# FFN tail: how the last token tile is scaled by the sub-norm weight, quantised, transposed and fed to the down projection

A Trainium2 kernel in raw Bass, reviewed for correctness before it was run.

## The reference

~~~python
import numpy as np
import jax
import jax.numpy as jnp
def _softmax(x, axis=-1):
    return jax.nn.softmax(x, axis=axis)
def _gelu(x):
    return jax.nn.gelu(x, approximate=True)
def _silu(x):
    return jax.nn.silu(x)
def _sigmoid(x):
    return jax.nn.sigmoid(x)
def _layernorm(x, axis=-1, eps=1e-05):
    m = jnp.mean(x, axis=axis, keepdims=True)
    v = jnp.var(x, axis=axis, keepdims=True)
    return (x - m) / jnp.sqrt(v + eps)
def _scatter_add(tgt, idx, src, axis=0):
    return tgt.at[idx].add(src)
def _segment_sum(src, seg, n):
    return jax.ops.segment_sum(src, seg, n)
kernel_name = 'mk_xattn_ffn_d1_seqx_r4_d64875'
def setup_inputs(seed: int=0):
    np.random.seed(seed)
    _w = jnp.asarray
    def _rec_inputs():
        import jax
        import jax.numpy as jnp
        _rk = jax.random.key(seed)
        x = -0.000125 + 0.9999 * jax.random.normal(jax.random.fold_in(_rk, 1), (8, 256, 512), jnp.float32)
        _lenS = 256 - jax.random.randint(jax.random.fold_in(_rk, 7), (8,), 0, max(1, 256 // 4) + 1, jnp.int32)
        _lenS2 = 256 - jax.random.randint(jax.random.fold_in(_rk, 8), (8,), 0, max(1, 256 // 4) + 1, jnp.int32)
        _ctx_2048P = jax.random.normal(jax.random.fold_in(_rk, 11), (8, 16, 512), jnp.float32)
        _ctx_2048c = jax.random.dirichlet(jax.random.fold_in(_rk, 511), 0.3 * jnp.ones((16,), jnp.float32), (8, 256))
        _ctx_2048t = jnp.einsum('bsk,bkd->bsd', _ctx_2048c, _ctx_2048P)
        _ctx_2048t = _ctx_2048t * jax.lax.rsqrt(jnp.mean(jnp.square(_ctx_2048t)) + 1e-12) * 0.953939
        ctx_2048 = -1.52775e-05 + 0.999936 * (_ctx_2048t + 0.3 * jax.random.normal(jax.random.fold_in(_rk, 611), (8, 256, 512), jnp.float32))
        _validS = jnp.arange(256)[None, :] < _lenS[:, None]
        _validS2 = jnp.arange(256)[None, :] < _lenS2[:, None]
        _causal = jnp.tril(jnp.ones((256, 256), dtype=bool))
        mask_BxS2_ff1 = jnp.where(jnp.ones((8, 256), dtype=bool), 1.0, 0.0).astype(jnp.float32)
        return (x, ctx_2048, mask_BxS2_ff1)
    x, ctx_2048, mask_BxS2_ff1 = _rec_inputs()
    def _L0_xattn_setup():
        import jax, jax.numpy as jnp
        import numpy as np
        H = 512
        NH = 16
        HD = H // NH
        FD = 64
        key = jax.random.key(seed)
        ks = jax.random.split(key, 12)
        B, S = (4, 1024)
        s = 1.0 / np.sqrt(H)
        sf = 1.0 / np.sqrt(HD)
        return {'query': jax.random.normal(ks[0], (B, S, H), jnp.float32), 'key': jax.random.normal(ks[1], (B, S, H), jnp.float32), 'value': jax.random.normal(ks[2], (B, S, H), jnp.float32), 'attention_mask': jnp.ones((B, S), jnp.float32), 'Wq': jax.random.normal(ks[3], (H, H), jnp.float32) * s, 'bq': jnp.zeros((H,), jnp.float32), 'Wk': jax.random.normal(ks[4], (H, H), jnp.float32) * s, 'bk': jnp.zeros((H,), jnp.float32), 'Wv': jax.random.normal(ks[5], (H, H), jnp.float32) * s, 'bv': jnp.zeros((H,), jnp.float32), 'Wqf': jax.random.normal(ks[6], (FD, HD), jnp.float32) * sf, 'Wkf': jax.random.normal(ks[7], (FD, HD), jnp.float32) * sf, 'Wo': jax.random.normal(ks[8], (H, H), jnp.float32) * s, 'bo': jnp.zeros((H,), jnp.float32)}
    _L0_xattn_all = _L0_xattn_setup()
    _L0_xattn_in = {k: v for k, v in _L0_xattn_all.items() if k in ('Wq', 'bq', 'Wk', 'bk', 'Wv', 'bv', 'Wqf', 'Wkf', 'Wo', 'bo')}
    del _L0_xattn_all
    def _L0_ffn_setup():
        import jax, jax.numpy as jnp
        import numpy as np
        EPS = 1e-05
        LN_EPS = 1e-06
        def activation_quant(x):
            scale = 127.0 / jnp.clip(jnp.max(jnp.abs(x), axis=-1, keepdims=True), EPS, None)
            return jnp.clip(jnp.round(x * scale), -128.0, 127.0) / scale
        def weight_quant(w):
            scale = 1.0 / jnp.clip(jnp.mean(jnp.abs(w)), EPS, None)
            return jnp.clip(jnp.round(w * scale), -1.0, 1.0) / scale
        def bit_linear(x, w):
            xq = x + jax.lax.stop_gradient(activation_quant(x) - x)
            wq = w + jax.lax.stop_gradient(weight_quant(w) - w)
            return jnp.einsum('bsh,oh->bso', xq, wq)
        def subln(x, g):
            var = jnp.mean(jnp.square(x), axis=-1, keepdims=True)
            return x * jax.lax.rsqrt(var + LN_EPS) * g
        key = jax.random.key(seed)
        k1, k2, k3, k4 = jax.random.split(key, 4)
        H, I = (512, 2048)
        B, S = (4, 512)
        return {'x': jax.random.normal(k1, (B, S, H), dtype=jnp.float32), 'w_gate': jax.random.normal(k2, (I, H), dtype=jnp.float32) * 0.02, 'w_up': jax.random.normal(k3, (I, H), dtype=jnp.float32) * 0.02, 'w_down': jax.random.normal(k4, (H, I), dtype=jnp.float32) * 0.02, 'subln_weight': jnp.ones((I,), dtype=jnp.float32)}
    _L0_ffn_all = _L0_ffn_setup()
    _L0_ffn_in = {k: v for k, v in _L0_ffn_all.items() if k in ('w_gate', 'w_up', 'w_down', 'subln_weight')}
    del _L0_ffn_all
    return {'x': x, 'ctx_2048': ctx_2048, 'mask_BxS2_ff1': mask_BxS2_ff1, 'L0_xattn_Wq': _L0_xattn_in['Wq'], 'L0_xattn_bq': _L0_xattn_in['bq'], 'L0_xattn_Wk': _L0_xattn_in['Wk'], 'L0_xattn_bk': _L0_xattn_in['bk'], 'L0_xattn_Wv': _L0_xattn_in['Wv'], 'L0_xattn_bv': _L0_xattn_in['bv'], 'L0_xattn_Wqf': _L0_xattn_in['Wqf'], 'L0_xattn_Wkf': _L0_xattn_in['Wkf'], 'L0_xattn_Wo': _L0_xattn_in['Wo'], 'L0_xattn_bo': _L0_xattn_in['bo'], 'L0_ffn_w_gate': _L0_ffn_in['w_gate'], 'L0_ffn_w_up': _L0_ffn_in['w_up'], 'L0_ffn_w_down': _L0_ffn_in['w_down'], 'L0_ffn_subln_weight': _L0_ffn_in['subln_weight']}
def reference(x, ctx_2048, mask_BxS2_ff1, L0_xattn_Wq, L0_xattn_bq, L0_xattn_Wk, L0_xattn_bk, L0_xattn_Wv, L0_xattn_bv, L0_xattn_Wqf, L0_xattn_Wkf, L0_xattn_Wo, L0_xattn_bo, L0_ffn_w_gate, L0_ffn_w_up, L0_ffn_w_down, L0_ffn_subln_weight):
    import jax
    import jax.numpy as jnp
    def _L0_xattn_ref(query, key, value, attention_mask, Wq, bq, Wk, bk, Wv, bv, Wqf, Wkf, Wo, bo):
        import jax, jax.numpy as jnp
        import numpy as np
        H = 512
        NH = 16
        HD = H // NH
        FD = 64
        B, Sq, _ = query.shape
        Sk = key.shape[1]
        def heads(x, W, b, S):
            return (x @ W.T + b).reshape(B, S, NH, HD).transpose(0, 2, 1, 3)
        q = heads(query, Wq, bq, Sq)
        k = heads(key, Wk, bk, Sk)
        v = heads(value, Wv, bv, Sk)
        q_prime = jax.nn.relu(jnp.einsum('bhnd,fd->bhnf', q, Wqf))
        k_prime = jax.nn.relu(jnp.einsum('bhnd,fd->bhnf', k, Wkf))
        k_prime = k_prime * attention_mask[:, None, :, None]
        kv = jnp.einsum('bhnf,bhne->bhfe', k_prime, v)
        qkv = jnp.einsum('bhmf,bhfe->bhme', q_prime, kv)
        k_sum = jnp.sum(k_prime, axis=2)
        qk_sum = jnp.einsum('bhmf,bhf->bhm', q_prime, k_sum)[..., None]
        out = qkv / (qk_sum + 1e-08)
        out = out.transpose(0, 2, 1, 3).reshape(B, Sq, H)
        return out @ Wo.T + bo
    def _L0_ffn_ref(x, w_gate, w_up, w_down, subln_weight):
        import jax, jax.numpy as jnp
        import numpy as np
        EPS = 1e-05
        LN_EPS = 1e-06
        def activation_quant(x):
            scale = 127.0 / jnp.clip(jnp.max(jnp.abs(x), axis=-1, keepdims=True), EPS, None)
            return jnp.clip(jnp.round(x * scale), -128.0, 127.0) / scale
        def weight_quant(w):
            scale = 1.0 / jnp.clip(jnp.mean(jnp.abs(w)), EPS, None)
            return jnp.clip(jnp.round(w * scale), -1.0, 1.0) / scale
        def bit_linear(x, w):
            xq = x + jax.lax.stop_gradient(activation_quant(x) - x)
            wq = w + jax.lax.stop_gradient(weight_quant(w) - w)
            return jnp.einsum('bsh,oh->bso', xq, wq)
        def subln(x, g):
            var = jnp.mean(jnp.square(x), axis=-1, keepdims=True)
            return x * jax.lax.rsqrt(var + LN_EPS) * g
        gate = bit_linear(x, w_gate)
        up = bit_linear(x, w_up)
        activated = up * jnp.square(jax.nn.relu(gate))
        activated = subln(activated, subln_weight)
        return bit_linear(activated, w_down)
    x = x + _L0_xattn_ref(_layernorm(x, axis=-1), ctx_2048, ctx_2048, mask_BxS2_ff1, L0_xattn_Wq, L0_xattn_bq, L0_xattn_Wk, L0_xattn_bk, L0_xattn_Wv, L0_xattn_bv, L0_xattn_Wqf, L0_xattn_Wkf, L0_xattn_Wo, L0_xattn_bo)
    x = x + _L0_ffn_ref(_layernorm(x, axis=-1), L0_ffn_w_gate, L0_ffn_w_up, L0_ffn_w_down, L0_ffn_subln_weight)
    return x
_drawn_inputs = setup_inputs
def setup_inputs(seed=0):
    import zlib
    import numpy as np
    out = dict(_drawn_inputs(seed))
    spreads = {'L0_xattn_bq': (0.0, 0.502),
     'L0_xattn_bk': (0.0, 0.502),
     'L0_xattn_bv': (0.0, 0.1),
     'L0_xattn_bo': (0.0, 0.1),
     'L0_ffn_subln_weight': (1.0, 0.2)}
    factors = {}
    for name, (base, spread) in spreads.items():
        noise = np.random.default_rng([zlib.crc32(name.encode()), seed]).standard_normal(out[name].shape)
        drawn = base * np.exp(spread * noise) if base else spread * noise
        out[name] = jnp.asarray(drawn.astype(out[name].dtype))
    for name, factor in factors.items():
        out[name] = (out[name] * factor).astype(out[name].dtype)
    return out
~~~

## The kernel before

This version passed the check below.

Parts that the change does not touch are left out, as marked.

~~~python
from contextlib import ExitStack
import concourse.bass as bass
from concourse import mybir
F32 = mybir.dt.float32
F16 = mybir.dt.float16
BF16 = mybir.dt.bfloat16
I16 = mybir.dt.int16
I16 = mybir.dt.int16
I8 = mybir.dt.int8
ALU = mybir.AluOpType
ACT = mybir.ActivationFunctionType
AX_X = mybir.AxisListType.X
RADD = bass.bass_isa.ReduceOp.add
P = 128
B, S, H = 8, 256, 512
NH, HD, FD, FF = 16, 32, 64, 2048
T = B * S
NT = T // P
GT = 4
G = NT // GT
GN = GT * P
BPG = GN // S
TPB = S // P
KC = H // P
PAIRS = NH // 2
FK = FF // P
NC = 3 * KC
ROUND = 1.5 * 2.0 ** 23
CW = FF // 2
NCH = NC * FF // CW
CPM = NCH // 3
KVW = 2 * HD + 2
XT = 3
STATS2_AT = range(3, 9)
LARGEST2_AT, SCALE2_AT, QUANTISE2_AT, CUBES2_AT = 9, 10, (10, 11), 11
NB = FF // 512
PAIRED = 3
EARLY = 12
LAG = 3
HALVED = NT - 2
QUAD = P // HD
W_SCALE = 16.0
F_SCALE = 4.0
KV_DOWN = 2.0 ** -8
DEN_SCALE = W_SCALE * F_SCALE * 4.0
LN_EPS, SUB_EPS, CLIP_EPS, DEN_EPS = 1e-5, 1e-6, 1e-5, 1e-8
def units(text):
    return [(u[0], int(u[1:])) for u in text.split()]
TURNS = [
    units(
        "F0 F1 F2 F3 F4 F5 F6 F7 Q0 Q1 S0 S1 S2 S3 "
        "R0 R1 R2 R3 Q2 Q3 K0 V0 R4 R5 R6 R7 K1 K2 "
        "N0 N1 K3 N2 N3 N4 N5 V1 V2 W0 N6 N7 V3 "),
    units(
        "F0 F1 F2 F3 O0 F4 F5 O1 F6 F7 S0 S1 Q0 Q1 "
        "Q2 O2 R0 R1 R2 R3 K0 V0 Q3 S2 S3 K1 R4 R5 "
        "R6 R7 O3 K2 V1 N0 N1 N2 N3 N4 N5 V2 K3 V3 "
        "N6 N7 W0 "),
    units(
# ... lines 60 to 69 left out
LAST_BANKS = {"O1": 4, "R0": 0, "R1": 1, "R2": 2, "R3": 3, "O2": 5, "R4": 0, "R5": 1, "R6": 6, "R7": 7,
              "O3": 4, "N0": 0, "N1": 1, "N2": 6, "N3": 7, "N4": 6, "N5": 7, "N6": 6, "N7": 7,
              "P0": 6, "P1": 7, "P2": 6, "P3": 7}
ACT_AFTER = [
# ... lines 74 to 141 left out
DVE_AFTER = [
# ... lines 143 to 181 left out
DVE_LATER = {14: (("quant2", 1),), 18: (("cubes2",),)}
STAGES = {
# ... lines 184 to 194 left out
PER = {s: sum(1 for u in TURNS[1] if u[0] == s) for s in STAGES}
OWN = [s for s in STAGES if s != "G"]
# ... lines 197 to 224 left out
BANK, BEFORE = lay_out()
class Chain:
    def __init__(self, eng, sem):
        self.eng, self.sem, self.base, self.turn, self.per, self.n = eng, sem, 0, None, 0, 0
    def start(self, turn=None, per=0, turns=1):
        self.turn, self.per, self.n, self.turns = turn, per, 0, turns
    def end(self):
        assert self.turn is None or self.n == self.per, (self.n, self.per)
        self.base += self.n * self.turns
    def __call__(self, instruction):
# ... lines 235 to 237 left out
        if self.turn is not None:
            at = self.turn * self.per + at
        self.eng.wait_ge(self.sem, at)
def layer_kernel(nc, x, ctxT, maskT, wqT, wkT, wvT, woT, wqfT, wkfT, bqT, bkT, bv, bo, wffn, sublnw, out):
    with ExitStack() as top:
        def keep(name, shape, dt=F32):
            return top.enter_context(nc.sbuf_tensor(name, shape, dt))
        ps = top.enter_context(nc.psum_tensor("ps", [P, 8, 512], F32))
# ... lines 246 to 254 left out
        xqb_ok = top.enter_context(nc.semaphore("xqb_ok"))
        xqT_in = [top.enter_context(nc.semaphore(f"xqT_in_{k}")) for k in range(XT)]
        ln2 = SecondLN(keep, lambda name: top.enter_context(nc.semaphore(name)), xs, xq, xmax)
        layer(nc, ps, xs, tern, area, ln2, wmean, x, ctxT, maskT, wqT, wkT, wvT, woT, wqfT, wkfT,
              bqT, bkT, bv, bo, wffn, xq, xqb, xqT, xqb_ok, xqT_in, xmax, sublnw, out)
def layer(nc, ps, xs, tern, area, ln2, wmean, x, ctxT, maskT, wqT, wkT, wvT, woT, wqfT, wkfT,
          bqT, bkT, bv, bo, wffn, xq, xqb, xqT, xqb_ok, xqT_in, xmax, sublnw, out):
    with ExitStack() as ctx:
        def sb(name, shape, dt=F32):
            return ctx.enter_context(nc.sbuf_tensor(name, shape, dt))
        def sem(name):
            return ctx.enter_context(nc.semaphore(name))
# ... lines 267 to 316 left out
        RAW = NC * FF // 2 // CW
# ... lines 318 to 373 left out
        SUM_ORDER = ((0, 1, 2, 3, 4, 5, 6, 7), (1, 3, 5, 7, 0, 2, 4, 6), (4, 5, 6, 7, 0, 1, 2, 3))
# ... lines 375 to 380 left out
        HALF = FF // 2
# ... lines 382 to 385 left out
        relu2 = qkT[:, :, :, :].rearrange("p k c n -> p (k c n)").bitcast(F32).rearrange("p (k n) -> p k n", k=R2)
        acts = (w32[:, FF:2 * FF], fh[:, :].bitcast(F32))
        actg = (v16[:, :, :, :, :].rearrange("p k t a n -> p (k t a n)").bitcast(F32)[:, 0:FF], fl[:, :].bitcast(F32))
        aq = [b.rearrange("p k n -> p (k n)").bitcast(BF16) for b in (xn2[:, :, :], o2[:, :, :])]
        aqT = [b.bitcast(BF16).rearrange("p c (k n) -> p (c k) n", n=P) for b in (
            ctxh[:, :, :], ctxl[:, :, :], xT[:, 0:KC, :])]
        res = o32
        cube = sb("cube", [P, NT])
        cube2 = sb("cube2", [P, NT])
        down_scale = sb("down_scale", [P, 1])
        k3 = sb("k3", [P, 1])
        ssq, fsd, top = sb("ssq", [P, NT]), sb("sdf", [P, NT]), sb("top", [P, NT])
        qs, dq = sb("qs", [P, NT]), sb("dq", [P, NT])
        amax = sb("amax", [P, NT, 2])
        mx, inv = sb("mx", [P, 1]), sb("inv", [P, 1])
        var, nt, frstd = sb("var", [P, 2]), sb("nt", [P, 2]), sb("rstdf", [P, 2])
        eps = sb("eps", [P, 1])
        subln_in = sem("subln_in")
        G_filled, U_filled, relu_ok, relu2_ok = sem("G_filled"), sem("U_filled"), sem("relu_ok"), sem("relu2_ok")
        acts_ok, actg_ok, ssq_ok = sem("acts_ok"), sem("actg_ok"), sem("ssq_ok")
        cube_ok, sd_ok, qs_ok = sem("cube_ok"), sem("sd_ok"), sem("qs_ok")
        scaled_ok, aq_ok = sem("scaled_ok"), sem("aq_ok")
        D_filled, res_ok = sem("D_filled"), sem("res_ok")
        aqT_in = [sem(f"aqT_in_{k}") for k in range(LAG)]
        last_aq_ok = sem("last_aq_ok")
        last_aqT_in = [[sem(f"last_aqT_in_{s}_{h}") for h in range(2)] for s in range(2)]
        out_done = [sem(f"out_done_{k}") for k in range(2)]
        ffn_chain = sem("ffn_chain")
        gate_w = [tern[:, c, :] for c in range(KC)]
        up_w = [tern[:, KC + c, :] for c in range(KC)]
        down_w = tern[:, 2 * KC:3 * KC, :].rearrange("p c (k n) -> p (c k) n", n=H)
        out_dram = out.rearrange("(t p) h -> t p h", p=P)
        def gate_acc(u):
            return ps[:, gate_bank(u), :]
        def up_acc(u):
            return ps[:, gate_bank(u) + 1, :]
        def down_bank(s):
            return ps[:, 6 + s % 2, :]
        def landed_in(s, ring):
            return 16 * (s // ring + 1)
        block = ctx.enter_context(nc.Block())
        @block.sync
        def _(sp):
            for c in range(KC):
# ... lines 430 to 548 left out
            raw_down_again(0)
            sp.dma_start(subln, sublnw.rearrange("(a n) -> a n", a=1).broadcast_to((P, FF))).then_inc(subln_in, 16)
            raw_down_again(1)
            raw_down_again(2)
            raw_down_again(3)
            turn_o(3, 0)
            turn_o(3, 1)
            turn_o(3, 2)
            turn_o(3, 3)
            def store(t):
                sp.wait_ge(res_ok, t + 1)
                sp.dma_start(out_dram[t], res[:, t % 2, :]).then_inc(out_done[t % 2], 16)
            for s in range(NT + LAG + 1):
                if s > LAG and s != NT:
                    store(s - LAG - 1)
                j = s + 2
                if j < NT:
                    sp.wait_ge(xqb_ok, j + 1)
                    if j >= XT:
                        sp.wait_ge(U_filled, NB * (j - XT + 1))
                    sp.dma_start_transpose(xqT[:, j % XT], xqb[:, j % 2, :]).then_inc(xqT_in[j % XT], 16)
                if s > HALVED and s <= NT:
                    t = s - 1
                    sp.wait_ge(D_filled, t - LAG + 1)
                    for h in ((0, 1) if t < NT - 1 else (1, 0)):
                        if t < NT - 1:
                            sp.wait_ge(aq_ok, HALVED + h + 1)
                        else:
                            sp.wait_ge(last_aq_ok, 2 - h)
                        sp.dma_start_transpose(aqT[t % LAG][:, FK // 2 * h:FK // 2 * h + FK // 2],
                                               aq[t % 2][:, HALF * h:HALF * h + HALF])\
                            .then_inc(last_aqT_in[t - HALVED][h], 16)
                    if s == NT:
                        store(s - LAG - 1)
                elif 1 <= s <= HALVED:
                    sp.wait_ge(aq_ok, s)
                    if s > LAG:
                        sp.wait_ge(D_filled, s - LAG)
                    sp.dma_start_transpose(aqT[(s - 1) % LAG], aq[(s - 1) % 2])\
                        .then_inc(aqT_in[(s - 1) % LAG], 16)
            for k in range(2):
                sp.wait_ge(out_done[k], 16 * NT // 2)
        @block.gpsimd
        def _(pool):
            nc.gpsimd.memset(featf, 0.0).then_inc(feat_zero, 1)
            nc.gpsimd.memset(magic[:, 0:1], ROUND).then_inc(magic_ok, 1)
            nc.gpsimd.memset(magic[:, 1:2], -ROUND).then_inc(magic_ok, 1)
            nc.gpsimd.memset(zero[:, :], 0.0).then_inc(magic_ok, 1)
            nc.gpsimd.memset(ones[:, :], 1.0).then_inc(magic_ok, 1)
            nc.gpsimd.memset(eps[:, :], SUB_EPS).then_inc(magic_ok, 1)
# ... lines 599 to 626 left out
            def add_bias(o, t):
                pool.wait_ge(bo_in, 16)
                pool.wait_ge(xn_ok, o * GT + t + 1)
                xt = xs[:, o * GT + t, :]
                nc.gpsimd.tensor_tensor(xt, xt, bob[:, :], ALU.add).then_inc(xb_ok, 1)
            def x_tile(o, t):
                n = o * GT + t
# ... lines 634 to 637 left out
                x, both = normed(n), split_x(n)
                nc.gpsimd.tensor_tensor(both[:, 0:H], x, zero[:, :].broadcast_to((P, H)), ALU.add).then_inc(xn_high, 1)
                pool.wait_ge(xn_high, n + 1)
                nc.gpsimd.tensor_tensor(both[:, H:2 * H], x, both[:, 0:H], ALU.subtract).then_inc(xn_split, 1)
            def o_tile(o, t):
                n = o * GT + t
# ... lines 644 to 653 left out
            def kv_low(o):
                pool.wait_ge(kv_high, o + 1)
                nc.gpsimd.tensor_tensor(kvl[:, :], kvf[:, :], kvh[:, :], ALU.subtract).then_inc(kv_split, 1)
            for t in range(GT):
                x_tile(0, t)
# ... lines 659 to 711 left out
            mask_columns(3)
            def whole(s):
                if s > 1:
                    pool.wait_ge(aqT_in[(s - 2) % LAG], landed_in(s - 2, LAG))
                low = actg[s % 2].bitcast(I16).rearrange("p (n k) -> p n k", k=2)[:, :, 0]
                width = FF if s < HALVED else HALF
                for h in range(FF // width):
                    pool.wait_ge(scaled_ok, s + h + 1)
                    part = slice(width * h, width * h + width)
                    nc.gpsimd.tensor_copy(aq[s % 2][:, part], low[:, part]).then_inc(aq_ok, 1)
            def subln_quarter(s, c):
                if c == 0 and s + 2 < NT:
# ... lines 724 to 727 left out
                if s == 0 and c == 0:
                    pool.wait_ge(subln_in, 16)
                    pool.wait_ge(filled["S"], G * 2 * BPG)
                if c == 0 and s > 1:
                    pool.wait_ge(aq_ok, s - 1)
                q = slice(512 * c, 512 * c + 512)
                pool.wait_ge(acts_ok, NB * s + c + 1)
                nc.gpsimd.tensor_tensor(actg[s % 2][:, q], acts[s % 2][:, q], subln[:, q], ALU.mult)\
                    .then_inc(actg_ok, 1)
                if c == 3 and s > 0:
                    whole(s - 1)
            add_bias(3, 0)
            kv_low(3)
            add_bias(3, 1)
            add_bias(3, 2)
            add_bias(3, 3)
            subln_quarter(0, 0)
            o_tile(3, 0)
            o_tile(3, 1)
            subln_quarter(0, 1)
            o_tile(3, 2)
            subln_quarter(0, 2)
            subln_quarter(0, 3)
            o_tile(3, 3)
            for s in range(1, NT):
                for c in range(NB):
                    subln_quarter(s, c)
        @block.scalar
        def _(act):
            for c in range(KC):
                act.wait_ge(wk_in[c], 16)
                nc.scalar.activation(wh["k"][:, c], wf["k"][:, c], ACT.Copy, scale=W_SCALE).then_inc(wk_high, 1)
                act.wait_ge(ctx0_in[c], 16)
                nc.scalar.activation(ctxh[:, c], ctxf[:, c], ACT.Copy).then_inc(ctx_high, 1)
            def weight(n):
                act.wait_ge(w_in[n], 16)
                nc.scalar.activation(wh[n][:, :, :], wf[n], ACT.Copy, scale=W_SCALE).then_inc(w_high, 1)
            def hi(stage, count, out, in_, func, **kw):
                act.wait_ge(filled[stage], count)
                nc.scalar.activation(out, in_, func, **kw).then_inc(high[stage], 1)
            def hi_k(o, m):
                hi("K", o * KC + m + 1, qkTh[:, m, :], ps[:, BANK["K", o, m], :], ACT.Identity, bias=bqk[:, 0, m:m + 1])
            def hi_v(o, t):
                hi("V", o * GT + t + 1, vh[:, t, :, 0:2 * HD],
                   ps[:, BANK["V", o, t], :].rearrange("p (a e) -> p a e", a=PAIRS),
                   ACT.Copy, scale=masks[:, o * GT + t:o * GT + t + 1])
# ... lines 774 to 776 left out
            def normalise(o, t):
                n = o * GT + t
                act.wait_ge(rstd_ok, o + 1)
                if n > 2:
                    act.wait_ge(xn_split, n if n > GT - 1 else 1)
                nc.scalar.activation(normed(n), xs[:, n, :], ACT.Identity, bias=shift[:, t:t + 1],
                                     scale=rstd[:, t:t + 1]).then_inc(xn_ok, 1)
# ... lines 784 to 809 left out
            def chunk(c):
# ... lines 811 to 821 left out
                nc.scalar.activation(ternh[:, c, :], wst[:, 0], ACT.Sign, bias=magic[:, 1:2]).then_inc(signed, 1)
            def extra(o, what, at):
                if what == "kvh":
                    act.wait_ge(drained["S"], (o + 1) * 2 * BPG)
# ... lines 826 to 840 left out
            def quarter(s, c):
# ... lines 842 to 847 left out
                if u >= R2:
                    act.wait_ge(acts_ok, u - R2 + 1)
                nc.scalar.activation(relu2[:, u % R2, :], relu[:, u % 2, :], ACT.Square).then_inc(relu2_ok, 1)
            def squares(s):
                act.wait_ge(acts_ok, NB * s + NB)
                if s > 0:
                    act.wait_ge(ssq_ok, s)
# ... lines 855 to 862 left out
            def scaled(s):
                act.wait_ge(qs_ok, s + 1)
                width = FF if s < HALVED else HALF
                for at in range(0, FF if s < NT - 1 else HALF, width):
                    part = actg[s % 2][:, at:at + width]
                    nc.scalar.activation(part, part, ACT.Identity, bias=magic[:, 0:1], scale=qs[:, s:s + 1])\
                        .then_inc(scaled_ok, 1)
            def step(s, c):
                quarter(s, c)
# ... lines 872 to 878 left out
            for o in range(G):
                for at, (stage, g, i) in zip(TURNS[o], turn(o)):
                    if stage in "FQRKV":
# ... lines 882 to 892 left out
                        elif stage == "R":
                            act.wait_ge(filled["S"], g * 2 * BPG + (2 if i < QUAD else 4))
                            hi("R", g * PAIRS + i + 1, qf[0][:, i, :], acc, ACT.Relu)
                        elif stage == "K":
                            act.wait_ge(filled["R"], o * PAIRS + (i // 2 + 1) * QUAD)
                            hi_k(g, i)
                        elif stage == "V":
                            act.wait_ge(filled["S"], o * 2 * BPG + (2 if i < TPB else 4))
                            hi_v(g, i)
                    elif stage == "G":
# ... lines 903 to 911 left out
        def _(dve):
            link, flink = Chain(dve, dve_chain), Chain(dve, ffn_chain)
            for c in range(KC):
                dve.wait_ge(wk_high, c + 1)
                nc.vector.scalar_tensor_tensor(out=wl["k"][:, c], in0=wf["k"][:, c], scalar=W_SCALE,
                                               in1=wh["k"][:, c], op0=ALU.mult, op1=ALU.subtract).then_inc(wk_low, 1)
                dve.wait_ge(ctx_high, c + 1)
                nc.vector.tensor_tensor(ctxl[:, c], ctxf[:, c], ctxh[:, c], ALU.subtract).then_inc(ctx_split, 1)
            def weight(n, count):
                dve.wait_ge(w_high, count)
# ... lines 922 to 924 left out
            def low(stage, count, out, in0, in1, scalar, op0):
                dve.wait_ge(high[stage], count)
                nc.vector.scalar_tensor_tensor(out=out, in0=in0, scalar=scalar, in1=in1, op0=op0,
                                               op1=ALU.subtract).then_inc(drained[stage], 1)
            def low_k(o, m):
                low("K", o * KC + m + 1, qkTl[:, m, :], ps[:, BANK["K", o, m], :], qkTh[:, m, :], bqk[:, 0, m:m + 1],
# ... lines 931 to 948 left out
            for c in range(KC):
                dve.wait_ge(wv_high, c + 1)
                nc.vector.scalar_tensor_tensor(out=wl["v"][:, c], in0=wf["v"][:, c], scalar=W_SCALE,
                                               in1=wh["v"][:, c], op0=ALU.mult, op1=ALU.subtract).then_inc(wv_low, 1)
            first_stats(0)
            dve.wait_ge(feat_high, 1)
            nc.vector.scalar_tensor_tensor(out=featl[:, :, :], in0=featf, scalar=F_SCALE, in1=feath[:, :, :],
                                           op0=ALU.mult, op1=ALU.subtract).then_inc(feat_ok, 1)
            first_ln(0)
            dve.wait_ge(small_in, 5 * 16)
            nc.vector.tensor_scalar(bqk[:, :, :], bqk[:, :, :], W_SCALE, None, ALU.mult).then_inc(bias_ok, 1)
            nc.vector.tensor_scalar(bvb[:, :, :], bvb[:, :, :], KV_DOWN, None, ALU.mult).then_inc(bias_ok, 1)
            link(nc.vector.tensor_scalar(maskh[:, :], masks[:, :], W_SCALE, None, ALU.mult))
            nc.vector.scalar_tensor_tensor(out=maskl[:, :], in0=masks[:, :], scalar=W_SCALE, in1=maskh[:, :],
                                           op0=ALU.mult, op1=ALU.subtract).then_inc(bias_ok, 2)
            dve.wait_ge(bias_ok, 4)
            for m in range(KC):
# ... lines 966 to 1003 left out
            def added(o, i):
# ... lines 1005 to 1007 left out
                nc.vector.scalar_tensor_tensor(out=xs[:, n, :], in0=ps[:, BANK["O", o, i], :], scalar=1.0 / W_SCALE,
                                               in1=xs[:, n, :], op0=ALU.mult, op1=ALU.add).then_inc(drained["O"], 1)
            def weight_scale(m):
                dve.wait_ge(filled["W"], m + 1)
# ... lines 1012 to 1015 left out
            def extra(o, what, n):
# ... lines 1017 to 1023 left out
                if o > 0:
# ... lines 1025 to 1028 left out
                    if what == "cubes2":
                        dve.drain()
                        cubes(slice(NT - 2 * GT, NT - GT))
                    if what == "large2":
                        ln2.largest(nc, dve, link)
                    if what == "scale2":
                        ln2.scale(nc, dve, link, 0, o - 1)
                    if what == "quant2":
                        ln2.quantise(nc, 0, o - 1, (2 * n, 2 * n + 1)).then_inc(quantised, 1)
            def cubes(c):
                flink(nc.vector.tensor_tensor(cube[:, c], xmax[:, c], xmax[:, c], ALU.mult))
                flink(nc.vector.tensor_tensor(cube[:, c], cube[:, c], xmax[:, c], ALU.mult))
                flink(nc.vector.tensor_scalar(cube[:, c], cube[:, c], k3[:, 0:1], None, ALU.mult))
                flink(nc.vector.tensor_tensor(cube2[:, c], cube[:, c], cube[:, c], ALU.mult))
                i = nc.vector.tensor_scalar(cube2[:, c], cube2[:, c], 1.0 / FF, None, ALU.mult)
                i.then_inc(cube_ok, 1)
            def multiply(s, c):
                u = NB * s + c
                dve.wait_ge(relu2_ok, u + 1)
                dve.wait_ge(U_filled, u + 1)
                nc.vector.tensor_tensor(acts[s % 2][:, 512 * c:512 * c + 512], relu2[:, u % R2, :],
                                        up_acc(u), ALU.mult).then_inc(acts_ok, 1)
            def largest(s, h):
                dve.wait_ge(actg_ok, NB * s + 2 * h + 2)
                return nc.vector.tensor_reduce(amax[:, s, h:h + 1],
                                               actg[s % 2][:, HALF * h:HALF * h + HALF], AX_X,
                                               ALU.max, apply_absolute_value=True)
            def quantiser(s):
                col = slice(s, s + 1)
                flink(largest(s, 1))
                flink(nc.vector.scalar_tensor_tensor(out=mx[:, :], in0=amax[:, s, 0:1], scalar=amax[:, s, 1:2],
                                                    in1=cube[:, col], op0=ALU.max, op1=ALU.mult))
                dve.wait_ge(sd_ok, s + 1)
                flink(nc.vector.scalar_tensor_tensor(out=top[:, col], in0=fsd[:, col], scalar=CLIP_EPS,
                                                    in1=mx[:, :], op0=ALU.mult, op1=ALU.max))
                flink(nc.vector.reciprocal(inv[:, :], top[:, col]))
                nc.vector.tensor_scalar(qs[:, col], inv[:, :], 127.0, cube[:, col], ALU.mult, ALU.mult)\
                    .then_inc(qs_ok, 1)
            def result_scales(pair):
                flink(nc.vector.tensor_tensor(var[:, :], ssq[:, pair], cube2[:, pair], ALU.mult))
                flink(nc.vector.tensor_scalar(var[:, :], var[:, :], SUB_EPS, None, ALU.add))
                newton(nc, flink, fsd[:, pair], var, nt, frstd)
                flink(nc.vector.scalar_tensor_tensor(out=dq[:, pair], in0=frstd[:, :], scalar=down_scale[:, 0:1],
                                                    in1=top[:, pair], op0=ALU.mult, op1=ALU.mult))
            def whole_last():
                s = NT - 1
                dve.wait_ge(aqT_in[(s - 2) % LAG], landed_in(s - 2, LAG))
                first, second = actg[s % 2][:, 0:HALF], actg[s % 2][:, HALF:FF]
                dve.wait_ge(qs_ok, s + 1)
                flink(nc.vector.tensor_scalar(second, second, qs[:, s:s + 1], ROUND, ALU.mult, ALU.add))
                nc.vector.tensor_scalar(aq[s % 2][:, HALF:FF], second, ROUND, None, ALU.subtract)\
                    .then_inc(last_aq_ok, 1)
                dve.wait_ge(scaled_ok, s + 2)
                nc.vector.tensor_scalar(aq[s % 2][:, 0:HALF], first, ROUND, None, ALU.subtract)\
                    .then_inc(last_aq_ok, 1)
            def result(s):
                dve.wait_ge(D_filled, s + 1)
                if s > 1:
                    dve.wait_ge(out_done[s % 2], landed_in(s - 2, 2))
                nc.vector.scalar_tensor_tensor(out=res[:, s % 2, :], in0=down_bank(s), scalar=dq[:, s:s + 1],
                                               in1=xs[:, s, :], op0=ALU.mult, op1=ALU.add).then_inc(res_ok, 1)
            def last_group(s):
                if s in STATS2_AT:
                    for n in (2 * STATS2_AT.index(s), 2 * STATS2_AT.index(s) + 1):
                        ln2.statistic(nc, G - 1, *divmod(n, 3))
                if s == LARGEST2_AT:
                    ln2.largest(nc, dve, flink)
                if s == SCALE2_AT:
                    ln2.scale(nc, dve, flink, 0, G - 1)
                if s in QUANTISE2_AT:
                    half = 2 * QUANTISE2_AT.index(s)
                    ln2.quantise(nc, 0, G - 1, (half, half + 1)).then_inc(quantised, 1)
                if s == CUBES2_AT:
                    cubes(slice(NT - GT, NT))
            def first_scales():
                flink(nc.vector.tensor_tensor(k3[:, :], wmean[:, 0:1], wmean[:, 0:1], ALU.mult))
                flink(nc.vector.tensor_scalar(k3[:, :], k3[:, :], wmean[:, 1:2], 127.0 ** -3, ALU.mult, ALU.mult))
                nc.vector.tensor_scalar(down_scale[:, :], wmean[:, 2:3], 1.0 / 127.0, None, ALU.mult)
                cubes(slice(0, NT - 2 * GT))
            def step(s, c):
                if s < NT:
                    multiply(s, c)
                if c == 0:
                    if 1 <= s <= NT:
                        quantiser(s - 1)
                    if s > LAG:
                        result(s - LAG - 1)
                    if s == NT:
                        whole_last()
                    last_group(s)
                if c == 2:
                    if s in range(2, NT + 1, 2):
                        result_scales(slice(s - 2, s))
                if c == 3 and s < NT:
                    largest(s, 0)
            for o in range(G):
                for at, (stage, g, i) in zip(TURNS[o], turn(o)):
                    acc = ps[:, BANK[stage, g, i], :]
                    if stage == "F":
                        t, h = divmod(i, 2)
                        parts = [k[:, t].rearrange("p (j h n) -> p j h n", j=2, h=2)[:, :, h] for k in kf]
                        low("F", g * 2 * GT + i + 1, parts[1], acc.rearrange("p (j n) -> p j n", j=2), parts[0],
                            0.0, ALU.max)
                    elif stage == "Q":
                        low("Q", g * KC + i + 1, qkTl[:, i, :], acc, qkTh[:, i, :], bqk[:, 1, i:i + 1], ALU.add)
                    elif stage == "S" and i % 2 == 1:
                        sums(g, i // 2)
                    elif stage == "R":
                        low("R", g * PAIRS + i + 1, qf[1][:, i, :], acc, qf[0][:, i, :], 0.0, ALU.max)
                    elif stage == "K":
                        low_k(g, i)
                    elif stage == "V":
                        low_v(g, i)
                    elif stage == "N" and i % 2 == 1:
                        divided(g, i // 2)
                    elif stage == "O":
# ... lines 1145 to 1157 left out
        def _(pe):
            def products(acc, pairs, first=True, last=True):
                for n, (a, b) in enumerate(pairs):
                    mm = nc.tensor.matmul(acc, a, b, start=first and n == 0, stop=last and n == len(pairs) - 1)
# ... lines 1162 to 1168 left out
            def bank_free(stage, o, i):
                for before, group, index in BEFORE[stage, o, i]:
                    pe.wait_ge(winv_ok if before == "W" else drained[before], group * PER[before] + index + 1)
            def key_features(o, t):
                for h in range(2):
                    bank_free("F", o, 2 * t + h)
                pe.wait_ge(feat_ok, 1)
                pe.wait_ge(drained["K"], o * KC + KC)
                terms = ((qkTh, feath), (qkTl, feath), (qkTh, featl))
                for c in range(KC):
# ... lines 1179 to 1187 left out
            def query_features(o, j):
                for r in range(QUAD):
                    bank_free("R", o, QUAD * j + r)
                pe.wait_ge(drained["Q"], o * KC + 2 * j + 2)
                terms = ((feath, qkTh), (feath, qkTl), (featl, qkTh))
                for n, (f, q) in enumerate(terms):
                    for k in range(2):
                        for r in range(QUAD):
                            rows = slice(HD * r, HD * r + HD)
                            mm = nc.tensor.matmul(ps[FD * k:FD * k + FD, BANK["R", o, QUAD * j + r], :],
                                                  f[rows, 1, FD * r:FD * r + FD], q[rows, 2 * j + k, :],
                                                  start=(n == 0), stop=(n == len(terms) - 1))
                            if n == len(terms) - 1 and k == 1:
                                mm.then_inc(filled["R"], 1)
            def gate_up(s, c):
                u = NB * s + c
                pe.wait_ge(xqT_in[s % XT], landed_in(s, XT))
                pe.wait_ge(signed, 2 * CPM)
                if u < PAIRED:
                    bank_free("G", 0, u)
                for weights, acc, free, fill in ((gate_w, gate_acc(u), relu_ok, G_filled),
                                                 (up_w, up_acc(u), acts_ok, U_filled)):
                    if u >= PAIRED:
                        pe.wait_ge(free, u - PAIRED + 1)
                    for k in range(KC):
                        mm = nc.tensor.matmul(acc, xqT[:, s % XT, k, :], weights[k][:, 512 * c:512 * c + 512],
                                              start=(k == 0), stop=(k == KC - 1))
                    mm.then_inc(fill, 1)
            def down(s):
                if s < HALVED:
                    pe.wait_ge(aqT_in[s % LAG], landed_in(s, LAG))
                if s >= 2:
                    pe.wait_ge(res_ok, s - 1)
                else:
                    pe.wait_ge(signed, NCH)
                    pe.wait_ge(drained["O"], G * GT)
                order = range(FK) if s < NT - 1 else [*range(FK // 2, FK), *range(FK // 2)]
                for n, k in enumerate(order):
                    if s >= HALVED and n % (FK // 2) == 0:
                        pe.wait_ge(last_aqT_in[s - HALVED][k // (FK // 2)], 16)
                    mm = nc.tensor.matmul(down_bank(s), aqT[s % LAG][:, k, :], down_w[:, k, :],
                                          start=(n == 0), stop=(n == FK - 1))
                mm.then_inc(D_filled, 1)
            def unit(stage, o, i):
                if stage == "F":
                    if i % 2 == 0:
                        key_features(o, i // 2)
                    return
                if stage == "R":
                    if i % QUAD == 0:
                        query_features(o, i // QUAD)
                    return
                if stage == "G":
                    gate_up(*divmod(i, NB))
                    return
                bank_free(stage, o, i)
                ps_bank = ps[:, BANK[stage, o, i], :]
                if stage == "K":
                    pe.wait_ge(ctx_split, (o + 1) * KC)
                    mm = products(ps_bank, [x for c in range(KC) for x in channels_first("k", (ctxh, ctxl), c, i)])
                elif stage == "Q":
                    pe.wait_ge(w_low, 1)
                    for k in range(2):
                        pe.wait_ge(xT_in[k], landed(o * GT + 2 + k))
                    mm = products(ps_bank, [x for c in range(KC) for x in channels_first("q", xTs, c, i)])
                elif stage == "V":
                    pe.wait_ge(ctx_split, (o + 1) * KC)
                    mm = products(ps_bank, [x for c in range(KC) for x in tokens_first("v", (ctxh, ctxl), c, i)])
                elif stage == "O":
                    pe.wait_ge(w_low, 2)
                    pe.wait_ge(oT_in[i % 2], landed(o * GT + i))
                    mm = products(ps_bank, [x for c in range(KC) for x in tokens_first("o", oTs, c, i)])
                elif stage == "W":
                    pe.wait_ge(weighed, (o + 1) * CPM)
                    pe.wait_ge(magic_ok, 4)
                    mm = nc.tensor.matmul(ps_bank[:, 0:CPM], ones[:, :], wsum[:, o * CPM:(o + 1) * CPM],
                                          start=True, stop=True)
                elif stage == "S":
                    b, j = divmod(i, 2)
                    pe.wait_ge(drained["F"], o * 2 * GT + 2 * TPB * (b + 1))
                    pe.wait_ge(drained["V"], o * GT + TPB * (b + 1))
                    pe.wait_ge(mask_cols, o * 2 + 2)
                    for k in range(4):
                        a = 4 * j + k
# ... lines 1272 to 1275 left out
                elif stage == "N":
                    t, j = divmod(i, 2)
                    pe.wait_ge(kv_split, o + 1)
                    pe.wait_ge(drained["R"], o * PAIRS + 4 * j + 4)
                    for k in range(4):
                        a = 4 * j + k
# ... lines 1282 to 1284 left out
            for c in range(KC):
                pe.wait_ge(wk_low, c + 1)
                pe.wait_ge(ctx_split, c + 1)
                for m in range(KC):
                    mm = products(ps[:, BANK["K", 0, m], :], channels_first("k", (ctxh, ctxl), c, m),
                                  c == 0, c == KC - 1)
                    if c == KC - 1:
                        mm.then_inc(filled["K"], 1)
            pe.wait_ge(wv_low, KC)
            for t in range(GT):
                products(ps[:, BANK["V", 0, t], :], [x for c in range(KC) for x in
# ... lines 1296 to 1304 left out
def mean_and_variance(nc, dve, link, stats, means, var, ready):
# ... lines 1306 to 1308 left out
    link(i)
    nc.vector.tensor_scalar(var[:, :], means[:, :, 1], LN_EPS, None, ALU.add).then_inc(ready, 1)
class SecondLN:
    def __init__(self, keep, sem, xs, xq, xmax):
# ... lines 1313 to 1360 left out
def kernel(**inputs):
# ... lines 1362 to 1384 left out
    aps = {k: nc.dram_tensor(f"in_{k}", v.shape, F32, kind="ExternalInput").ap() for k, v in arrays.items()}
    out = nc.dram_tensor("out", (T, H), F32, kind="ExternalOutput").ap()
# ... lines 1387 to 1390 left out
~~~

## The change

The change shortens the dependency chain at the end of the FFN, where only the last token tile is in flight. The last quarter of that tile's sub-norm multiply moves from GpSimd to the Vector engine, so GpSimd can go straight on to quantising tile 14. The last tile is then quantised, transposed and multiplied in three parts (`LAST_PARTS`: two quarters, then a half), so the first transpose and matmuls can start sooner. The result of tile 12 is drained inside the last quantiser, while the Vector engine would otherwise wait for the square root.

~~~diff
--- before.py
+++ after.py
@@ -37,8 +37,9 @@
 PAIRED = 3
 EARLY = 12
 LAG = 3
 HALVED = NT - 2
+LAST_PARTS = ((FF // 2, FF // 4), (3 * FF // 4, FF // 4), (0, FF // 2))
 QUAD = P // HD
 W_SCALE = 16.0
 F_SCALE = 4.0
 KV_DOWN = 2.0 ** -8
@@ -406,10 +407,10 @@
         cube_ok, sd_ok, qs_ok = sem("cube_ok"), sem("sd_ok"), sem("qs_ok")
         scaled_ok, aq_ok = sem("scaled_ok"), sem("aq_ok")
         D_filled, res_ok = sem("D_filled"), sem("res_ok")
         aqT_in = [sem(f"aqT_in_{k}") for k in range(LAG)]
-        last_aq_ok = sem("last_aq_ok")
-        last_aqT_in = [[sem(f"last_aqT_in_{s}_{h}") for h in range(2)] for s in range(2)]
+        last_actg_ok, last_aq_ok = sem("last_actg_ok"), sem("last_aq_ok")
+        last_aqT_in = [[sem(f"last_aqT_in_{s}_{h}") for h in range(2 + s)] for s in range(2)]
         out_done = [sem(f"out_done_{k}") for k in range(2)]
         ffn_chain = sem("ffn_chain")
         gate_w = [tern[:, c, :] for c in range(KC)]
         up_w = [tern[:, KC + c, :] for c in range(KC)]
@@ -569,16 +570,16 @@
                     sp.dma_start_transpose(xqT[:, j % XT], xqb[:, j % 2, :]).then_inc(xqT_in[j % XT], 16)
                 if s > HALVED and s <= NT:
                     t = s - 1
                     sp.wait_ge(D_filled, t - LAG + 1)
-                    for h in ((0, 1) if t < NT - 1 else (1, 0)):
+                    parts = ((0, HALF), (HALF, HALF)) if t < NT - 1 else LAST_PARTS
+                    for h, (at, width) in enumerate(parts):
                         if t < NT - 1:
                             sp.wait_ge(aq_ok, HALVED + h + 1)
                         else:
-                            sp.wait_ge(last_aq_ok, 2 - h)
-                        sp.dma_start_transpose(aqT[t % LAG][:, FK // 2 * h:FK // 2 * h + FK // 2],
-                                               aq[t % 2][:, HALF * h:HALF * h + HALF])\
-                            .then_inc(last_aqT_in[t - HALVED][h], 16)
+                            sp.wait_ge(last_aq_ok, h + 1)
+                        sp.dma_start_transpose(aqT[t % LAG][:, at // P:(at + width) // P],
+                                               aq[t % 2][:, at:at + width]).then_inc(last_aqT_in[t - HALVED][h], 16)
                     if s == NT:
                         store(s - LAG - 1)
                 elif 1 <= s <= HALVED:
                     sp.wait_ge(aq_ok, s)
@@ -749,10 +750,11 @@
             subln_quarter(0, 2)
             subln_quarter(0, 3)
             o_tile(3, 3)
             for s in range(1, NT):
-                for c in range(NB):
+                for c in range(NB if s < NT - 1 else NB - 1):
                     subln_quarter(s, c)
+            whole(NT - 2)
         @block.scalar
         def _(act):
             for c in range(KC):
                 act.wait_ge(wk_in[c], 16)
@@ -1048,17 +1050,28 @@
                 dve.wait_ge(U_filled, u + 1)
                 nc.vector.tensor_tensor(acts[s % 2][:, 512 * c:512 * c + 512], relu2[:, u % R2, :],
                                         up_acc(u), ALU.mult).then_inc(acts_ok, 1)
             def largest(s, h):
-                dve.wait_ge(actg_ok, NB * s + 2 * h + 2)
+                dve.wait_ge(actg_ok, min(NB * s + 2 * h + 2, NB * NT - 1))
+                if s == NT - 1 and h == 1:
+                    dve.wait_ge(last_actg_ok, 1)
                 return nc.vector.tensor_reduce(amax[:, s, h:h + 1],
                                                actg[s % 2][:, HALF * h:HALF * h + HALF], AX_X,
                                                ALU.max, apply_absolute_value=True)
+            def last_quarter():
+                s = NT - 1
+                q = slice(FF - 512, FF)
+                dve.wait_ge(acts_ok, NB * NT)
+                dve.wait_ge(aq_ok, s - 1)
+                nc.vector.tensor_tensor(actg[s % 2][:, q], acts[s % 2][:, q], subln[:, q], ALU.mult)\
+                    .then_inc(last_actg_ok, 1)
             def quantiser(s):
                 col = slice(s, s + 1)
                 flink(largest(s, 1))
                 flink(nc.vector.scalar_tensor_tensor(out=mx[:, :], in0=amax[:, s, 0:1], scalar=amax[:, s, 1:2],
                                                     in1=cube[:, col], op0=ALU.max, op1=ALU.mult))
+                if s == NT - 1:
+                    result(s - LAG)
                 dve.wait_ge(sd_ok, s + 1)
                 flink(nc.vector.scalar_tensor_tensor(out=top[:, col], in0=fsd[:, col], scalar=CLIP_EPS,
                                                     in1=mx[:, :], op0=ALU.mult, op1=ALU.max))
                 flink(nc.vector.reciprocal(inv[:, :], top[:, col]))
@@ -1072,16 +1085,17 @@
                                                     in1=top[:, pair], op0=ALU.mult, op1=ALU.mult))
             def whole_last():
                 s = NT - 1
                 dve.wait_ge(aqT_in[(s - 2) % LAG], landed_in(s - 2, LAG))
-                first, second = actg[s % 2][:, 0:HALF], actg[s % 2][:, HALF:FF]
                 dve.wait_ge(qs_ok, s + 1)
-                flink(nc.vector.tensor_scalar(second, second, qs[:, s:s + 1], ROUND, ALU.mult, ALU.add))
-                nc.vector.tensor_scalar(aq[s % 2][:, HALF:FF], second, ROUND, None, ALU.subtract)\
-                    .then_inc(last_aq_ok, 1)
-                dve.wait_ge(scaled_ok, s + 2)
-                nc.vector.tensor_scalar(aq[s % 2][:, 0:HALF], first, ROUND, None, ALU.subtract)\
-                    .then_inc(last_aq_ok, 1)
+                for at, width in LAST_PARTS:
+                    part = actg[s % 2][:, at:at + width]
+                    if at > 0:
+                        flink(nc.vector.tensor_scalar(part, part, qs[:, s:s + 1], ROUND, ALU.mult, ALU.add))
+                    else:
+                        dve.wait_ge(scaled_ok, s + 2)
+                    nc.vector.tensor_scalar(aq[s % 2][:, at:at + width], part, ROUND, None, ALU.subtract)\
+                        .then_inc(last_aq_ok, 1)
             def result(s):
                 dve.wait_ge(D_filled, s + 1)
                 if s > 1:
                     dve.wait_ge(out_done[s % 2], landed_in(s - 2, 2))
@@ -1110,16 +1124,18 @@
                     multiply(s, c)
                 if c == 0:
                     if 1 <= s <= NT:
                         quantiser(s - 1)
-                    if s > LAG:
+                    if s > LAG and s != NT:
                         result(s - LAG - 1)
                     if s == NT:
                         whole_last()
                     last_group(s)
                 if c == 2:
                     if s in range(2, NT + 1, 2):
                         result_scales(slice(s - 2, s))
+                if c == 3 and s == NT - 1:
+                    last_quarter()
                 if c == 3 and s < NT:
                     largest(s, 0)
             for o in range(G):
                 for at, (stage, g, i) in zip(TURNS[o], turn(o)):
@@ -1220,12 +1236,16 @@
                     pe.wait_ge(res_ok, s - 1)
                 else:
                     pe.wait_ge(signed, NCH)
                     pe.wait_ge(drained["O"], G * GT)
-                order = range(FK) if s < NT - 1 else [*range(FK // 2, FK), *range(FK // 2)]
-                for n, k in enumerate(order):
-                    if s >= HALVED and n % (FK // 2) == 0:
-                        pe.wait_ge(last_aqT_in[s - HALVED][k // (FK // 2)], 16)
+                parts = ((0, FF),)
+                if s >= HALVED:
+                    parts = ((0, HALF), (HALF, HALF)) if s < NT - 1 else LAST_PARTS
+                order = [(k, h, k == at // P) for h, (at, width) in enumerate(parts)
+                         for k in range(at // P, (at + width) // P)]
+                for n, (k, h, first) in enumerate(order):
+                    if s >= HALVED and first:
+                        pe.wait_ge(last_aqT_in[s - HALVED][h], 16)
                     mm = nc.tensor.matmul(down_bank(s), aqT[s % LAG][:, k, :], down_w[:, k, :],
                                           start=(n == 0), stop=(n == FK - 1))
                 mm.then_inc(D_filled, 1)
             def unit(stage, o, i):
~~~

## The check

The check is the build for the chip, then a run in the instruction-level simulator with its race detector on. The run must end, and the outputs must be finite and agree with the reference within bounds. The ways it can end:

A. it passes
B. a data race: two accesses to the same memory (SBUF, PSUM or DRAM) that nothing orders, a PSUM bank conflict among them
C. a semaphore race: a wait that different increments can meet, or an increment or clear that is not ordered with a wait and can change what the wait sees
D. deadlock or hang: instructions wait on each other for ever, whether the build finds the cycle, the simulator stops, or the run times out
E. NaN or inf turns up in an output or on the way
F. wrong values: finite, but they differ from the reference by more than the check allows
G. a read of memory that was never written or still holds another tile's data, or an access out of bounds
H. the build refuses the kernel: no space, an operand or instruction that the hardware rules do not allow, or a check of the builder such as low-precision accumulation
I. the chip stops the program with an error

## The review, before the run

Constants used: NT=16, NB=4, LAG=3, HALVED=14, FF=2048, HALF=1024, P=128.

**`actg_ok`, one increment fewer.** GpSimd now runs three quarters for tile 15, so the total is 63. `largest` waits on `min(NB * s + 2 * h + 2, NB * NT - 1)`. That gives at most 60 for s≤14, 62 for (15,0) and 63 for (15,1). The missing quarter is covered by `dve.wait_ge(last_actg_ok, 1)`. No visible wait still asks for 64.

**`last_quarter` operands.**
- `acts[1]` is written by `multiply(15,3)` on the same engine, and `wait_ge(acts_ok, 64)` orders it.
- `actg[1][:, 1536:2048]` last held tile 13, which ACT `scaled(13)` rewrote and GpSimd `whole(13)` read. `aq_ok` reaches 14 exactly when `whole(13)` ends, and the code waits for s-1=14. This is the same guard `subln_quarter(15,0)` uses.
- `subln` arrives by DMA. GpSimd waited on `subln_in` before its first quarter, and its later `aq_ok` increment carries that order to the Vector engine.
- GpSimd's concurrent quarter (15,2) writes columns 1024–1535, which are disjoint.

**`whole(NT - 2)` after the loop.** It used to be called from `subln_quarter(15,3)`, and the explicit call replaces that one. It waits for `aqT_in[0]`≥80 (tiles 0,3,6,9,12 give 5×16) and `scaled_ok` 15 and 16. It raises `aq_ok` to 15 and 16, as SP expects.

**`result(12)` moved.** At s=16 the old call was `result(16-4)`, and the quantiser now calls `result(15-3)`. With `s != NT` on the old call, each tile is still drained once and in order.
- It needs `D_filled` 13 and `out_done[0]`≥96. The latter is six stores, ending with `store(10)` at SP step 14.
- `down(12)` needs the transpose issued at SP step 13 and `res_ok` 11.
- Neither needs `qs_ok` 16, so there is no cycle.
- `dq[12]` was written by `result_scales(slice(12,14))` at step (14,2).
- Bank 6 is then released to `down(14)` by `res_ok` 13.

**Three-part quantise.** In `whole_last`, `qs_ok` 16 follows both `actg_ok` 63 and `last_actg_ok`. The two upper quarters are rounded in place with `flink` between the two instructions. The lower half waits for `scaled_ok` 17 (14+2+1), which `scaled(15)` supplies. `last_aq_ok` reaches 3, and SP waits 1, 2, 3 in the same part order. `aq[1]` is free because of `aqT_in[1]`≥80.

**Transposes and `aqT[0]`.** SP waits for `D_filled` 13, so `down(12)` has finished reading the buffer. Destinations are blocks 8:12, 12:16 and 0:8, matching source columns 1024:1536, 1536:2048 and 0:1024. A 512-wide transpose already exists for `xqT`. All transposes stay on the SP queue.

**`down`.** For s=15 the order is 8–11, 12–15, 0–7, with one wait on `last_aqT_in[1][h]` at the first k of each part. Tile 14 keeps two parts. Earlier tiles get all of 0–15 and no part wait. `start` and `stop` follow n, so there is one accumulation group of 16. `2 + s` creates two and three semaphores, each incremented once by 16.

**Deadlock around the tail.** `last_quarter`'s wait for `aq_ok` 14 is weaker than the following `largest(15,0)` wait for `actg_ok` 62, since GpSimd runs `whole(13)` first. GpSimd's `whole(14)` depends on `quantiser(14)` at step (15,0), which is already past.

**Numerics.** The same fp32 product runs on another engine, and the rounding by `ROUND` is unchanged. No new SBUF or PSUM is allocated, and only two semaphores are added.

**Least trusted place.** The left-out body of ACT `squares` matters most. If it waited for `actg_ok` 64, the kernel would hang. The visible part waits on `acts_ok` and its own `ssq_ok`. The latter looks like a guard on a separate scratch output, so such a wait is unlikely.

Chances: A 92%, B 2%, C 1%, D 3%, E 0.3%, F 0.9%, G 0.3%, H 0.4%, I 0.1%.

Forecast: A

## The result

The version passed the check. It also gave the right result on a Trainium2 chip.

## An earlier try

An earlier version of this change failed with a data race:

~~~text
RaceCondition: Single-core race (core 0)
WRITE(fl) without proper synchronization with prior op READ(fl) which is Pool instruction #218, but this WRITE is only synchronized with Pool instructions through #217.
Prior Instruction I-913 :  PL TensorCopy wait:S[scaled_ok]>=14 out=[dt.bfloat16@o2_set:[[2048, 128], [1, 2048]]] in=[dt.int16@fl_set:[[4096, 128], [2, 2048]]]  update:S[aq_ok]++1
Current Instruction I-3473 : DVE TensorTensor wait:S[acts_ok]>=64 out=[dt.float32@fl_set+1536:[[2048, 128], [1, 512]]] in=[dt.float32@fh_set+1536:[[2048, 128], [1, 512]], dt.float32@w16_set+1536:[[8192, 128], [1, 512]]] op=AluOpType.mult  update:S[last_actg_ok]++1
~~~

From that version to this one:

~~~diff
--- before.py
+++ after.py
@@ -1055,18 +1055,19 @@
                 if s == NT - 1 and h == 1:
                     dve.wait_ge(last_actg_ok, 1)
                 return nc.vector.tensor_reduce(amax[:, s, h:h + 1],
                                                actg[s % 2][:, HALF * h:HALF * h + HALF], AX_X,
                                                ALU.max, apply_absolute_value=True)
             def last_quarter():
                 s = NT - 1
                 q = slice(FF - 512, FF)
                 dve.wait_ge(acts_ok, NB * NT)
+                dve.wait_ge(aq_ok, s - 1)
                 nc.vector.tensor_tensor(actg[s % 2][:, q], acts[s % 2][:, q], subln[:, q], ALU.mult)\
                     .then_inc(last_actg_ok, 1)
             def quantiser(s):
                 col = slice(s, s + 1)
                 flink(largest(s, 1))
                 flink(nc.vector.scalar_tensor_tensor(out=mx[:, :], in0=amax[:, s, 0:1], scalar=amax[:, s, 1:2],
                                                     in1=cube[:, col], op0=ALU.max, op1=ALU.mult))
                 if s == NT - 1:
                     result(s - LAG)
~~~

## Which parts matter

Each of these was run through the same check:

- the change without its part at lines 573 to 580 (from `for h in ((0, 1) if t < NT - 1 else (1, 0)):`) of the kernel before: failed with a data race ("RaceCondition: Single-core race (core 0) / WRITE(o2) without proper synchronization with prior op READ(o2) that updates last_aqT_in_1_1 to 16, but this WRITE only waited on last_aqT_in_1_1 >= 0. The prior op is SDMA packets on HWDGE queue of SP (qSPDynamicHW) engines 0,1,2,3,4,5,6,7,8,9,10,11,12,13,14,15 (#143 on engine 0). / Prior Instruction I-380 :  SP DmaTransposeAnt wait:S[last_aq_ok]>=1 out=[dt.bfloat16@ctxh_set+1024:[[2048, 128], [128, 8], [1, 128]]] in=[dt.bfloat16@o2_set+1024:[[2048, 128], [1, 1024]]] tile_src_rows=16 tile_src_cols=128  update:S")
- the change without its part at lines 1076 to 1114 (from `first, second = actg[s % 2][:, 0:HALF], actg[s % 2][:, HALF:FF]`) of the kernel before: failed with a data race ("PsumBankConflict: PSUM bank conflict (core 0): DVE READ(ps) and the earlier PE WRITE(ps) both use PSUM bank 6, partitions 0-31, and nothing orders them: the earlier instruction is PE instruction #2853 and engine DVE is only synchronized with PE instructions through #2835. Two engines may not access one 2048-byte PSUM bank within the same 32-partition quadrant at the same time, reads included and whether or not their bytes overlap (here partitions 0-127 on PE and 0-127 on DVE): the bank is one single-ported RAM per partition and the hardware does not arbi")

## Why

The version passes, and each risky place taken up below is held by a wait, a matching count or a guard on a call.

**The sub-norm quarter on the Vector engine.** `last_quarter` writes `actg[1][:, 1536:2048]`. `whole(13)` on GpSimd reads the same storage. Before the change that quarter ran on GpSimd, in the same stream as `whole(13)` and behind GpSimd's own `aq_ok` wait. On the Vector engine neither carries over.

The earlier try had only `dve.wait_ge(acts_ok, NB * NT)` and failed with `WRITE(fl)` against a GpSimd `TensorCopy` that waits for `scaled_ok` at 14. `whole` waits for `s + h + 1`, so that copy is `whole(13)`. The Vector engine was synchronised through #217, one instruction short. This fits the code: `largest(14,1)` waits for `actg_ok` 60, which quarter (14,3) raises, and `whole(13)` follows that quarter directly.

The line `dve.wait_ge(aq_ok, s - 1)` asks for 14, the value `whole(13)` leaves. The wait closes no cycle. On the Vector engine it stands at step (15,3). `whole(13)` needs `scaled(13)`, which needs the `qs_ok` that `quantiser(13)` raised at step (14,0), earlier in the same Vector stream.

**One drain per tile.** `result(12)` moved into `quantiser(15)`, and the old call is guarded by `s != NT`. Its `res_ok` increment is the thirteenth, and `down(14)` waits for exactly 13 before it reuses `down_bank`, which is bank 6 for even tiles.

The run without lines 1076 to 1114 restored both the unguarded call and the old two-part `whole_last`. It failed with a bank 6 conflict between a Vector read and a TensorE write. That fits a second `result(12)`: its `D_filled` wait of 13 is already met, while the first call has already released the bank to `down(14)`. The message names no tile. The old `whole_last` reads no PSUM in the lines shown, so it does not explain this error.

**Three parts, one order.** `whole_last`, SP and `down` all walk `LAST_PARTS`. SP waits for `last_aq_ok` at `h + 1`, so each transpose reads only columns already written.

The run without lines 573 to 580 kept the old half-width transpose behind `last_aq_ok` 1. That value now means only columns 1024 to 1535 are ready. The transpose read 1024 columns from `o2_set+1024`, and the run failed with a `WRITE(o2)` nothing orders after that read. In that variant `last_aqT_in[1][2]` would also never rise while `down(15)` waits for it. The race was reported first, so that hang was not seen.

**Within a part.** `flink` orders the in-place rounding before the subtraction that reads it. The lower half waits for `scaled_ok` 17, which is 14 from tiles 0 to 13, two from tile 14 and one from tile 15.

**Counts.** GpSimd raises `actg_ok` 63 times. `min(NB * s + 2 * h + 2, NB * NT - 1)` caps the wait at 63, and `last_actg_ok` covers the rest. A wait for 64 would have hung. `whole(NT - 2)` replaces the call that left with quarter (15,3). Without it `aq_ok` would stop at 14 while SP asks for 15. Both slips were not run.

**Numerics.** The product has the same fp32 operands, and the `ROUND` steps keep their form. `down(15)` only needs each block k once, and `start` and `stop` follow `n`.

**Not settled.** No run shown dropped the `down` part, the GpSimd part or the cap alone, so for those the evidence is the code and the final pass. No time is shown, so whether the tail became shorter is open.

## On a chip

A simulator pass by itself leaves open how the engines and DMAs overlap on silicon; here the version also gave the right result on a Trainium2 chip, though how many runs that covers is not shown. The Trainium skill's page "PSUM — Partial Sum Buffer" says the hardware does not arbitrate bank collisions and can return wrong data, so the bank 6 order has to rest on the `D_filled` and `res_ok` waits and the single drain in the code, not on timing.

## The review in hindsight

The forecast was right. The deciding step was the check of `last_quarter`: the review saw that `actg[1][:, 1536:2048]` "last held tile 13, which ACT `scaled(13)` rewrote and GpSimd `whole(13)` read", and that "`aq_ok` reaches 14 exactly when `whole(13)` ends". The earlier try failed on exactly that pair of accesses when the wait was missing.

Two other steps match the runs with a part left out. "With `s != NT` on the old call, each tile is still drained once" covers the bank 6 conflict. "SP waits 1, 2, 3 in the same part order" covers the race on `o2`.

The counts of 63 for `actg_ok`, 17 for `scaled_ok` and 80 for `aqT_in[1]` agree with the code shown. No real flaw stands out. The place it trusted least, the left-out body of `squares`, turned out harmless, and it put only 3% on the hang it feared there.

## What to carry to other kernels

When an operation moves to another engine, list the earlier readers and writers of its destination, and the producers of its operands, that its old engine's program order or that engine's own waits covered, and check that the new engine is ordered after each of them. A semaphore raised one instruction before such a reader is not enough, as the earlier try showed. When a drain moves, check that its old call no longer runs for that tile, because a second read can come after the bank has been released. When a producer is split into finer parts, check every consumer's width and wait together, because the first signal may now mean less than the consumer takes it to mean.
